# Gated long convolution with generated filters, beside a squared-ReLU feed-forward

A Trainium2 kernel in raw Bass, and a series of changes to it. Each change is traced through the code, then its result is given.

The kernel runs four stages: `setup_stage` prepares filters and weights, `project_stage` normalises and projects `x`, `mix_stage` runs the long convolution beside the feed-forward layer, and `output_stage` applies the gate, projects and adds the sum. `project_stage` walks 16 chunks of 512 rows: the tensor engine transposes a chunk into the PSUM buffer `pT`, the scalar engine copies it to `xnT` and to the high part `xn[0]`, and the vector engine subtracts to get the low part `xn[1]`. `mix_stage` walks 64 channel groups, with convolution tiles loaded into two alternating buffers by the sync engine and, by run-time flags, middle tiles `Tmid` and far tiles added. Every engine has its own instruction stream, and counting semaphores, most with thresholds computed from the chunk or group number, order one engine against another.

## The inputs

The reference program's inputs, by name, type and shape:

~~~text
L0_attn_x: float32 [4, 2048, 256]
L0_attn_in_proj_w: float32 [256, 768]
L0_attn_in_proj_b: float32 [768]
L0_attn_out_proj_w: float32 [256, 256]
L0_attn_out_proj_b: float32 [256]
L0_attn_freqs: float32 [2, 3]
L0_attn_mlp_w1: float32 [2, 7, 64]
L0_attn_mlp_b1: float32 [2, 64]
L0_attn_mlp_w2: float32 [2, 64, 64]
L0_attn_mlp_b2: float32 [2, 64]
L0_attn_mlp_w3: float32 [2, 64, 256]
L0_attn_mlp_b3: float32 [2, 256]
L0_attn_decay: float32 [2, 256]
L0_attn_conv_w: float32 [2, 3, 1, 256]
L0_attn_conv_b: float32 [2, 256]
L0_attn_gate_w: float32 [2, 256, 256]
L0_attn_gate_b: float32 [2, 256]
L0_ffn_fast_b: float32 [16, 16]
L0_ffn_w_fc: float32 [1024, 256]
L0_ffn_w_proj: float32 [256, 1024]
L0_ffn_u: float32 [1024, 16]
L0_ffn_v: float32 [16, 256]
L0_ffn_gate: float32 []
~~~

## The kernel

This version passes the check below. Parts that the changes do not touch are left out, as marked.

~~~python
from contextlib import ExitStack
import concourse.bass as bass
from concourse import mybir
F32 = mybir.dt.float32
F32R = mybir.dt.float32r
I32 = mybir.dt.int32
ALU = mybir.AluOpType
ACT = mybir.ActivationFunctionType
AX = mybir.AxisListType
P = 128
B, L, D = 4, 2048, 256
KT = D // P
HID, RANK = 1024, 16
HT = HID // P
ORDERS, FO, EMB = 2, 64, 3
CH = 512
TT = CH // P
CPB = L // CH
NCH = B * CPB
NA = L // P
BW = 64
SIDES = P // BW
SLOTS_V = D // SIDES
TB = CH // BW
NB = L // BW
PADDED = BW - 1 + L
NEAR = 5
MID = 2
FARS = (NB - NEAR - MID) // NEAR
MID_FROM = (NEAR - 1) * BW + 1
FAR_FROM = (NEAR + MID - 1) * BW + 1
GC = 8
PAIR = GC // SIDES // SIDES
GROUPS = ORDERS * D // GC
GPI = D // GC // (NCH // ORDERS)
ITERS = NCH // ORDERS
ROUND = 12582912.0
TWO_PI = 6.283185
LEAST_NORMAL = 1.17549435e-38
SLOTS = 4
TIME_ROW = 64
def setup_stage(nc, hbm, ident, bv_row, flag, V, GC1, Wv, Win, Wgate, eps, half, load_first, norm):
    (in_w, in_b, out_b, freqs, w1, b1, w2, b2, w3, b3, decay, gate_w, fast_b, w_fc, w_proj, u, v, gate,
     filters, fc_hi, fc_lo, proj_t, scales) = hbm
    with ExitStack() as ctx:
        def sb(name, shape, dt=F32):
            return ctx.enter_context(nc.sbuf_tensor(name, shape, dt))
        def sem(name):
            return ctx.enter_context(nc.semaphore(name))
# ... lines 50 to 96 left out
        ps = ctx.enter_context(nc.psum_tensor("ps_setup", [P, 8, 512], F32))
# ... lines 98 to 100 left out
        FREQ_LOADS, RANK_LOADS, FILTER_LOADS, PROJ_LOADS, TERN_LOADS = 4, 4, 11, 5, 2
# ... lines 102 to 118 left out
            def load(dst, src, s):
                sp.dma_start(dst, src).then_inc(s, 16)
# ... lines 121 to 178 left out
        def _(pool):
            pool.iota(jint, [[1, L]], base=0, channel_multiplier=0).then_inc(iota_ready, 1)
            pool.iota(prow[:, :], [[0, 1]], base=0, channel_multiplier=1).then_inc(iota_ready, 1)
            pool.memset(ident[:, :], 0.0).then_inc(ident_zero, 1)
            pool.wait_ge(ident_zero, 1)
            pool.affine_select(out=ident[:, :], in_=ident[:, :], compare_op=ALU.not_equal, fill=1.0, base=0,
                               pattern=[[-1, P]], channel_multiplier=1).then_inc(ident_ready, 1)
            pool.memset(eps[:, :], 1e-5).then_inc(eps_ready, 1)
            pool.memset(half[:, :], -0.5).then_inc(eps_ready, 1)
            pool.wait_ge(eps_ready, 2)
            rstd(pool, 0, True)
            normalise(pool, 0, 0)
        @block.vector
        def _(dve):
# ... lines 193 to 239 left out
            def filter_tile(w):
# ... lines 241 to 243 left out
                dve.scalar_tensor_tensor(out=hT[:, w, :], in0=features[:, ::-1] if w < KT else features,
                                         scalar=b3s[:, w:w + 1], in1=hT[:, w, :], op0=ALU.add, op1=ALU.mult).then_inc(h_ready, 1)
                dve.wait_ge(h_ready, w + 1)
                for i, (first, end) in enumerate(((MID_FROM, FAR_FROM), (FAR_FROM, L))):
# ... lines 248 to 265 left out
            dve.tensor_tensor(weff_lo[:, :, :].rearrange("p k h -> p (k h)"), upper,
                              weff_hi[:, :, :].bitcast(F32).rearrange("p k h -> p (k h)"), ALU.subtract).then_inc(weff_lo_ready, 1)
            dve.wait_ge(srow_mm, 1)
            dve.tensor_copy(srow[:, :], ps[:, 4, 0:D]).then_inc(srow_ready, 1)
# ... lines 270 to 278 left out
        def _(act):
            act.wait_ge(uT_mm, 1)
            act.activation(uT[:, :], ps[0:RANK, 0:2, :].rearrange("p a b -> p (a b)"), ACT.Copy).then_inc(rank_ready, 1)
            act.wait_ge(m1_mm, 1)
            act.activation(m1[:, :], ps[0:RANK, 2, 0:D], ACT.Identity, scale=gcol[0:RANK, :]).then_inc(rank_ready, 1)
            act.wait_ge(t_ready, 1)
            act.activation(enc[TIME_ROW:TIME_ROW + 1, :], t[TIME_ROW:TIME_ROW + 1, :], ACT.Copy).then_inc(t_row_ready, 1)
            act.wait_ge(angle_ready, 1)
            act.activation(enc[0:TIME_ROW, :], enc[0:TIME_ROW, :], ACT.Sin, scale=TWO_PI).then_inc(enc_ready, 1)
            def window(w):
                act.activation(hT[:, w, :], t[:, ::-1] if w < KT else t, ACT.Exp, scale=ndec[:, w:w + 1]).then_inc(win_ready, 1)
            act.wait_ge(ndec_ready, 1)
            window(0)
            window(1)
            act.wait_ge(l1_mm, 1)
            act.activation(h1, lower, ACT.Gelu, bias=b1s[:, :]).then_inc(h1_ready, 1)
            act.wait_ge(proj_in, 16 * PROJ_LOADS)
            act.activation(Win[0][:, :, :], win_f[:, :, :], ACT.Copy).then_inc(hi_ready, 1)
            act.wait_ge(l2_mm, 1)
            act.activation(h2, lower, ACT.Gelu, bias=b2s[:, :]).then_inc(h2_ready, 1)
            act.activation(Wgate[0][:, :, :], gw_f[:, :, :], ACT.Copy).then_inc(hi_ready, 1)
            window(2)
            window(3)
            act.wait_ge(weff_mm, 1)
            act.activation(weff_hi[:, :, :].rearrange("p k h -> p (k h)"), upper, ACT.Copy).then_inc(weff_hi_ready, 1)
            act.wait_ge(projT_mm, 1)
            act.activation(projT, lower, ACT.Copy).then_inc(proj_ready, 1)
        @block.tensor
        def _(pe):
# ... lines 308 to 358 left out
def wait_alone(eng, sem, value, passed):
    eng.wait_ge(sem, value)
    eng.sem_inc(passed, 1)
# ... lines 362 to 365 left out
def norm_steps(xt, norms, eps, half, x_loaded, stat_done, aggr_done, rstd_step, xn_ready, dve_passed, pool_passed):
    stats, mv, ve, rs, nt = norms[:, :, 0:6], norms[:, :, 6:8], norms[:, :, 8], norms[:, :, 9], norms[:, :, 10]
    def statistics(dve, c, c0, first=False):
        if not first:
            dve.wait_ge(xn_ready, c)
        dve.wait_ge(x_loaded[c0 % 2], (c - c0 % 2) * 8 + 16)
        for i in range(TT):
            dve.bn_stats(stats[:, i, :], xt[c0 % 2][:, i, :]).then_inc(stat_done, 1)
        for i in range(TT):
            wait_alone(dve, stat_done, 4 * c + i + 1, dve_passed)
            dve.bn_aggr(mv[:, i, :], stats[:, i, :]).then_inc(aggr_done, 1)
    def rstd(pool, c, first=False):
# ... lines 378 to 384 left out
        pool.wait_ge(rstd_step, r + 2)
        pool.tensor_tensor(nt, rs, rs, ALU.mult).then_inc(rstd_step, 1)
        pool.wait_ge(rstd_step, r + 3)
        pool.tensor_tensor(nt, nt, ve, ALU.mult).then_inc(rstd_step, 1)
        wait_alone(pool, rstd_step, r + 4, pool_passed)
        pool.tensor_scalar(nt, nt, -0.5, 1.5, ALU.mult, ALU.add).then_inc(rstd_step, 1)
        pool.wait_ge(rstd_step, r + 5)
        pool.tensor_tensor(rs, rs, nt, ALU.mult).then_inc(rstd_step, 1)
    def normalise(pool, c, c0):
        wait_alone(pool, rstd_step, 6 * c + 6, pool_passed)
# ... lines 395 to 401 left out
def project_stage(nc, x, xnT_hbm, gc2_hbm, ident, bv_row, V, GC1, Wv, Win, Wgate, eps, xt, x_loaded, xn_ready, norm, taps, bias_in, gc2_saved):
    with ExitStack() as ctx:
        def sb(name, shape, dt=F32):
            return ctx.enter_context(nc.sbuf_tensor(name, shape, dt))
        def sem(name):
            return ctx.enter_context(nc.semaphore(name))
# ... lines 408 to 416 left out
        pT = ctx.enter_context(nc.psum_tensor("pT", [P, KT, CH], F32))
        pn = ctx.enter_context(nc.psum_tensor("pn", [P, TB, SLOTS_V], F32))
        pc = ctx.enter_context(nc.psum_tensor("pc", [P, 4, CH], F32))
# ... lines 420 to 447 left out
        def batch(eng, s, s0):
            return s // CPB if isinstance(s, int) else batch_of[eng.engine] + s0 // CPB
        def blocks(row):
            return row.rearrange("p (b j) -> p b j", j=BW)
        def mixed(c):
# ... lines 453 to 459 left out
        def _(sp):
            sp.sem_inc(gc2_saved, 16)
            def load_x(c, c0):
                sp.dma_start(xt[c0 % 2][:, :, :], x_tile(x, c)).then_inc(x_loaded[c0 % 2], 16)
            def step(s, s0):
                front, ahead, back = has(s0)
                if s0 + 3 < NCH:
                    wait_alone(sp, xT_mm, s + 2, sp_passed)
                    load_x(s + 3, s0 + 3)
                if ahead:
                    for part, done in ((0, xn_hi_done), (1, xn_split)):
                        wait_alone(sp, done, s + 2, sp_passed)
                        sp.dma_start(xnT_hbm[part, bass.ds(s + 1, 1)].rearrange("c p k t -> (c p) k t"),
                                     xn[part][:, :, :].bitcast(F32)).then_inc(xn_saved[part], 16)
                if back:
                    wait_alone(sp, gc_done, 4 * s + 4, sp_passed)
                    sp.dma_start(gc2_hbm[bass.ds(s - 1, 1)].rearrange("c p k t -> (c p) k t"), xc[:, KT:2 * KT, :]).then_inc(gc2_saved, 16)
            steps(sp, step)
            for part in range(2):
                sp.wait_ge(xn_saved[part], 16 * NCH)
        @block.gpsimd
        def _(pool):
            def step(s, s0):
                if s0 + 2 < NCH:
                    rstd(pool, s + 2)
                    normalise(pool, s + 2, s0 + 2)
            steps(pool, step)
        @block.vector
        def _(dve):
# ... lines 489 to 491 left out
            def step(s, s0):
# ... lines 493 to 507 left out
                def tap(c, k_, before, done):
                    if back:
                        dve.wait_ge(before, 4 * s - 4 + c + 1)
                        dve.scalar_tensor_tensor(out=mixed(c), in0=tapped(ctrl[1 - par], c, k_), scalar=kw[:, c, k_:k_ + 1],
                                                 in1=mixed(c), op0=ALU.mult, op1=ALU.add).then_inc(done, 1)
                def low(c):
                    if back:
                        dve.wait_ge(xc_hi_done, 4 * s - 4 + c + 1)
                        dve.tensor_tensor(blocks(xcs[c // KT][1][:, c % KT, :]), mixed(c), blocks(xcs[c // KT][0][:, c % KT, :].bitcast(F32)),
                                          ALU.subtract).then_inc(xc_split, 1)
                def gated(c):
                    dve.wait_ge(gate_done, 4 * s - 4 + c + 1)
                    dve.tensor_tensor(mixed(c), blocks(pc[:, c, :]), mixed(c), ALU.mult).then_inc(gc_done, 1)
                if s0 >= 0:
                    halo(0)
# ... lines 523 to 537 left out
                if front:
                    dve.wait_ge(v_mm, s + 1)
                    dve.tensor_tensor(V[:, :, bass.ds(batch(dve, s, s0), 1), TB * k:TB * k + TB].rearrange("p c n a -> p c (n a)"),
                                      pn[:, :, :].rearrange("p i c -> p c i"),
                                      bv_row[:, :].unsqueeze(2).broadcast_to([P, SLOTS_V, TB]), ALU.add).then_inc(v_stored, 1)
                if back:
                    gated(0)
                    gated(1)
                if ahead:
                    dve.wait_ge(xnT_done, s + 2)
                    dve.wait_ge(xn_hi_done, s + 2)
                    if s0 >= 0:
                        dve.wait_ge(xn_saved[1], 16 * s + 16)
                    dve.tensor_tensor(xn[1][:, :, :], xnT[:, :, :], xn[0][:, :, :].bitcast(F32), ALU.subtract).then_inc(xn_split, 1)
                if s0 + 2 < NCH:
                    statistics(dve, s + 2, s0 + 2)
                if back:
                    gated(2)
                    gated(3)
            steps(dve, step)
        @block.scalar
        def _(act):
            act.activation(table[:, :], eps[:, 0:1], ACT.Sigmoid)
            act.wait_ge(bias_in, 16 * 11)
            def step(s, s0):
                front, ahead, back = has(s0)
                par = s0 % 2
                def control(c):
                    if front:
                        act.wait_ge(ctrl_mm, 4 * s + c + 1)
                        act.activation(ctrl[par][:, c, 1:CH + 1], pc[:, c, ::-1] if c < KT else pc[:, c, :], ACT.Identity, bias=cb[:, c:c + 1]).then_inc(ctrl_copied, 1)
                def first_tap(c):
                    if back:
# ... lines 571 to 573 left out
                def high(c):
                    if back:
                        act.wait_ge(xc_ready, 4 * s + c + 1)
                        act.activation(blocks(xcs[c // KT][0][:, c % KT, :]), mixed(c), ACT.Copy).then_inc(xc_hi_done, 1)
                def sigmoid(c):
                    act.wait_ge(gate_mm, 4 * s + c + 1)
                    act.activation(pc[:, c, :], pc[:, c, :], ACT.Sigmoid, bias=gb[:, c:c + 1]).then_inc(gate_done, 1)
# ... lines 581 to 597 left out
                first_tap(3)
                high(2)
                high(3)
                if back:
                    sigmoid(0)
                    sigmoid(1)
                if ahead:
                    act.wait_ge(xT_mm, s + 2)
                    if s0 >= 0:
                        act.wait_ge(v_mm, s + 1)
                        act.wait_ge(xn_split, s + 1)
                    act.activation(xnT[:, :, :], pT[:, :, :], ACT.Copy).then_inc(xnT_done, 1)
                    if s0 >= 0:
                        act.wait_ge(xn_saved[0], 16 * s + 16)
                    act.activation(xn[0][:, :, :], pT[:, :, :], ACT.Copy).then_inc(xn_hi_done, 1)
                if back:
                    sigmoid(2)
                    sigmoid(3)
                    act.wait_ge(gcT_mm, s + 1)
                    pk = (s0 - 1) % 4
                    act.activation(GC1[:, :, bass.ds(batch(act, s - 1, s0 - 1), 1), TB * pk:TB * pk + TB].rearrange("p c n a -> p c (n a)"),
                                   pn[:, :, :].rearrange("p i c -> p c i"), ACT.Copy).then_inc(gc1_stored, 1)
            steps(act, step)
        @block.tensor
        def _(pe):
# ... lines 623 to 625 left out
            def step(s, s0):
                front, ahead, back = has(s0)
                if front:
                    pe.wait_ge(xn_split, s + 1)
                    for c in range(4):
                        if s0 >= 1:
# ... lines 632 to 637 left out
                    if s0 >= 1:
                        pe.wait_ge(gc1_stored, s)
                    pe.wait_ge(xnT_done, s + 1)
                    for i in range(TB):
                        ts = slice(i * BW, (i + 1) * BW)
                        for k in range(KT):
                            for side in range(SIDES):
                                last = pe.matmul(pn[side * BW:(side + 1) * BW, i, :].rearrange("p (h c) -> p h c", h=KT),
                                                 xnT[:, k, ts], Wv_sides[:, k, :, side, :], start=(k == 0), stop=(k == KT - 1))
                    last.then_inc(v_mm, 1)
                def gates(o):
                    pe.wait_ge(xc_split, 4 * s - 4 + KT * o + KT)
# ... lines 650 to 656 left out
                            ws = slice(co * P, (co + 1) * P)
                            last = split_mm(pe, pc[:, c, :], (Wgate[0][:, KT * o + k, ws], Wgate[1][:, KT * o + k, ws]),
                                            (xcs[o][0][:, k, :], xcs[o][1][:, k, :]), k == 0, k == KT - 1)
                        last.then_inc(gate_mm, 1)
                if back:
                    gates(0)
                if ahead:
                    pe.wait_ge(xn_ready, s + 2)
                    if s0 >= 0:
                        pe.wait_ge(xnT_done, s + 1)
                        pe.wait_ge(xn_hi_done, s + 1)
                    for k in range(KT):
                        for i in range(TT):
                            last = pe.transpose(pT[:, k, i * P:(i + 1) * P], xt[(s0 + 1) % 2][:, i, k * P:(k + 1) * P], ident[:, :])
                    last.then_inc(xT_mm, 1)
                if back:
                    gates(1)
                    pe.wait_ge(gc_done, 4 * s + KT)
                    if front:
                        pe.wait_ge(v_stored, s + 1)
# ... lines 677 to 682 left out
def mix_stage(nc, load_output, xf_saved, gc2_saved, x, filters, fc_hi, fc_lo, proj_t, xnT_hbm, xf_hbm, out_b, scales, flag, V, GC1):
    with ExitStack() as ctx:
        def sb(name, shape, dt=F32):
            return ctx.enter_context(nc.sbuf_tensor(name, shape, dt))
        def sem(name):
            return ctx.enter_context(nc.semaphore(name))
        wfc = [sb("wfc_hi", [P, KT, HID], F32R), sb("wfc_lo", [P, KT, HID], F32R)]
        wproj = sb("wproj", [P, HT, D], F32R)
        T = [sb(f"T{i}", [P, SIDES * PAIR, NEAR * BW]) for i in range(2)]
# ... lines 692 to 700 left out
        py = [ctx.enter_context(nc.psum_tensor(f"py{i}", [P, SIDES, 2 * PAIR, B, NB], F32)) for i in range(2)]
        pf = [ctx.enter_context(nc.psum_tensor(f"pf{i}", [P, CH], F32)) for i in range(2)]
        pp = ctx.enter_context(nc.psum_tensor("pp", [P, TT, D], F32))
        w_in = [sem("fc_hi_in"), sem("fc_lo_in"), sem("proj_in")]
        bo_in, srow_in = sem("bo_in"), sem("srow_in")
        sp_passed, pool_passed, pe_passed = sem("sp_passed"), sem("pool_passed"), sem("pe_passed")
        T_loaded = [sem(f"T_loaded{i}") for i in range(2)]
        group_mm, window_done = sem("group_mm"), sem("window_done")
        far_loaded, far_used = sem("far_loaded"), sem("far_used")
        y_out = sem("y_out")
        mid_loaded = [sem(f"mid_loaded{i}") for i in range(2)]
        xn_loaded = sem("xn_loaded")
        xb_loaded, xb_biased = sem("xb_loaded"), sem("xb_biased")
        scaled = sem("scaled")
        xf_ready = sem("xf_ready")
        fc_mm = sem("fc_mm")
        relu_done = sem("relu_done")
        sq_done, r_hi_done = sem("sq_done"), sem("r_hi_done")
        r_split = sem("r_split")
        proj_mm = sem("proj_mm")
# ... lines 721 to 726 left out
            with eng.Fori(0, ITERS) as m:
                body(m, m + ITERS * order)
        def lags(order, A0, count):
            return BW * (NB - A0 - count) if order == 0 else BW * A0
        def channels(m, g):
            return m * (GPI * PAIR) + g * PAIR
        @block.sync
        def _(sp):
            sp.sem_inc(group_mm, 2)
            for i in range(2):
                sp.sem_inc(mid_loaded[i], 16 * SIDES)
            tail = sp.value_load(flag[0:1, 0:1], min_val=0, max_val=1)
            def loads(order, far):
                def body(m, it):
                    for g in range(GPI):
                        G = it * GPI + g
                        def load(buf, A0, count, s):
                            first = lags(order, A0, count)
                            for side in range(SIDES):
                                row = channels(m, g) * SIDES + (order * D + side * SLOTS_V)
                                sp.dma_start(buf[side * BW:(side + 1) * BW], hankel[:, bass.ds(row, SIDES * PAIR), first:first + count * BW]).then_inc(s, 16)
                        wait_alone(sp, group_mm, G + 1, sp_passed)
                        load(T[g % 2], 0, NEAR, T_loaded[g % 2])
                        middle = sp.value_load(flag[0:1, bass.ds(G + 1, 1)], min_val=0, max_val=1)
                        with sp.If(middle > 0):
                            load(Tmid[g % 2], NEAR, MID, mid_loaded[g % 2])
                        with sp.Else():
                            wait_alone(sp, mid_loaded[g % 2], it * (GPI * 8 * SIDES) + (g // 2 + 1) * (16 * SIDES), sp_passed)
                            sp.sem_inc(mid_loaded[g % 2], 16 * SIDES)
                        if far:
                            wait_alone(sp, group_mm, G + 2, sp_passed)
                            for j in range(FARS):
                                load(T[1 - g % 2], NEAR + MID + NEAR * j, NEAR, far_loaded)
                                wait_alone(sp, far_used, G * FARS + (j + 1), sp_passed)
                groups(sp, order, body)
            with sp.If(tail > 0):
                for order in range(ORDERS):
                    loads(order, True)
            with sp.Else():
                for order in range(ORDERS):
                    loads(order, False)
            sp.wait_ge(y_out, GROUPS // ORDERS + 2)
            sp.wait_ge(xf_saved, 16 * SLOTS)
            load_output(sp)
        @block.gpsimd
        def _(pool):
            x_tiles = x.rearrange("n (q i p) d -> (n q) p i d", i=TT, p=P)
            def load_xn(c, i):
                for part in range(2):
                    pool.dma_start(xm[part][:, i, :, :].bitcast(F32), xnT_hbm[part, bass.ds(c, 1)].rearrange("c p k t -> (c p) k t")).then_inc(xn_loaded, 16)
            def load_xb(it, first=False):
                if not first:
                    wait_alone(pool, xf_saved, it * 16, pool_passed)
                pool.dma_start(xb[:, :, :], x_tiles[bass.ds(it, 1)].rearrange("c p i d -> (c p) i d")).then_inc(xb_loaded, 16)
                wait_alone(pool, xb_loaded, it * 16 + 16, pool_passed)
                pool.tensor_tensor(xb[:, :, :], xb[:, :, :], bo_row[:, :].unsqueeze(1).broadcast_to([P, TT, D]), ALU.add).then_inc(xb_biased, 1)
            def save_xf(it):
                wait_alone(pool, xf_ready, it + 2, pool_passed)
                pool.dma_start(xf_hbm[bass.ds(it, 1)].rearrange("c p i d -> (c p) i d"), xb[:, :, :]).then_inc(xf_saved, 16)
            load_xn(0, 0)
            pool.dma_start(bo_row[:, :], bass.AP(out_b.tensor, 0, [[0, P], [1, D]])).then_inc(bo_in, 16)
            pool.dma_start(srow[:, :], bass.AP(scales.tensor, 0, [[0, P], [1, D]])).then_inc(srow_in, 16)
            pool.wait_ge(xn_loaded, 32)
            load_xn(1, 1)
            pool.wait_ge(bo_in, 16)
            load_xb(0, True)
            with pool.Fori(0, NCH // 2 - 1) as pair:
                for i in range(2):
                    c = pair * 2 + (1 + i)
                    wait_alone(pool, fc_mm, c * HT + HT, pool_passed)
                    wait_alone(pool, xn_loaded, c * 32 + 32, pool_passed)
                    load_xn(c + 1, i)
                    save_xf(c - 1)
                    load_xb(c)
            save_xf(NCH - 2)
            load_xb(NCH - 1)
            save_xf(NCH - 1)
        @block.vector
        def _(dve):
            dve.wait_ge(gc2_saved, 16 * NCH + 16)
            dve.sem_inc(y_out, 2)
            dve.sem_inc(r_split, 2)
            dve.wait_ge(srow_in, 16)
            def finish(it):
                dve.wait_ge(proj_mm, it * HT + HT + 2)
                dve.tensor_tensor(pp[:, :, :], pp[:, :, :], srow[:, :].unsqueeze(1).broadcast_to([P, TT, D]), ALU.mult).then_inc(scaled, 1)
                dve.wait_ge(scaled, it + 1)
                dve.wait_ge(xb_biased, it + 1)
                dve.tensor_tensor(xb[:, :, :], pp[:, :, :], xb[:, :, :], ALU.add).then_inc(xf_ready, 1)
            def body(m, it, order):
                for g in range(GPI):
                    for j in range(2):
                        uu = it * HT + (2 * g + j)
                        dve.wait_ge(relu_done, uu + 3)
                        dve.tensor_tensor(r[j][:, :], r[j][:, :], r[j][:, :], ALU.mult).then_inc(sq_done, 1)
                        dve.wait_ge(r_hi_done, uu + 1)
                        dve.tensor_tensor(r_lo[j][:, :], r[j][:, :], r_hi[j][:, :].bitcast(F32), ALU.subtract).then_inc(r_split, 1)
                    G = it * GPI + g
                    out = Vs[:, :, bass.ds(channels(m, g), PAIR), :]
                    y = py[g % 2][:, :, 0:PAIR, :, :].rearrange("p r l n a -> p r l (n a)")
                    dve.wait_ge(group_mm, G + 3)
                    if order == 0:
                        dve.tensor_tensor(out, y, Gs[:, :, bass.ds(channels(m, g), PAIR), :], ALU.mult).then_inc(y_out, 1)
                    else:
                        dve.tensor_copy(out, y).then_inc(y_out, 1)
                finish(it)
            for order in range(ORDERS):
                groups(dve, order, lambda m, it: body(m, it, order))
        @block.scalar
        def _(act):
            for i, (dst, src) in enumerate(((wfc[0], fc_hi), (wfc[1], fc_lo), (wproj, proj_t))):
                act.dma_start(dst[:, :, :].bitcast(F32), src).then_inc(w_in[i], 16)
            act.sem_inc(relu_done, 2)
            def window(order, m, it, g):
                G = it * GPI + g
                act.wait_ge(group_mm, G + 1)
                if order:
                    act.wait_ge(y_out, G - GROUPS // ORDERS + 3)
                act.activation(vwin[g % 2][:, :, :, :, :].rearrange("p b l n a -> p b l (n a)"),
                               Vs[:, :, bass.ds(channels(m, g), PAIR), :], ACT.Copy).then_inc(window_done, 1)
            def activate(it, m):
                uu, j = it * HT + m, m % 2
                act.wait_ge(fc_mm, uu + HT + 1)
                act.wait_ge(r_split, uu + 1)
                act.activation(r[j][:, :], pf[j][:, :], ACT.Relu).then_inc(relu_done, 1)
                act.wait_ge(sq_done, uu + 1)
                act.wait_ge(proj_mm, uu + 1)
                act.activation(r_hi[j][:, :], r[j][:, :], ACT.Copy).then_inc(r_hi_done, 1)
            def body(order, m, it, last):
                for g in range(GPI):
                    if g < GPI - 1:
                        window(order, m, it, g + 1)
                    elif not last:
                        window(order, m + 1, it + 1, 0)
                    elif order < ORDERS - 1:
                        window(order + 1, 0, it + 1, 0)
                    activate(it, 2 * g)
                    activate(it, 2 * g + 1)
            window(0, 0, 0, 0)
            for order in range(ORDERS):
                with act.Fori(0, ITERS - 1) as m:
                    body(order, m, m + ITERS * order, False)
                body(order, ITERS - 1, ITERS * order + ITERS - 1, True)
        @block.tensor
        def _(pe):
# ... lines 872 to 897 left out
            def mixed(order, far):
                def body(m, it):
                    for g in range(GPI):
                        G = it * GPI + g
                        def conv(tile, l, A0, count):
                            for A in range(A0, A0 + count):
                                j = A - A0 if order else A0 + count - 1 - A
                                for side in range(SIDES):
                                    rows = slice(side * BW, (side + 1) * BW)
                                    for q in range(SIDES):
                                        last = pe.matmul(py[g % 2][q * BW:(q + 1) * BW, side, l, :, A:NB],
                                                         tile[rows, q * PAIR + l, j * BW:(j + 1) * BW],
                                                         vwin[g % 2][rows, q, l, :, 0:NB - A],
                                                         start=(l == 0 and A == 0), stop=True, skip_group_check=True)
                            return last
                        pe.wait_ge(y_out, G + 1)
                        pe.wait_ge(window_done, G + 1)
                        wait_alone(pe, T_loaded[g % 2], it * (GPI * 8 * SIDES) + (g // 2 + 1) * (16 * SIDES), pe_passed)
                        conv(T[g % 2], 0, 0, NEAR)
                        middle = pe.value_load(flag[0:1, bass.ds(G + 1, 1)], min_val=0, max_val=1)
                        with pe.If(middle > 0):
                            wait_alone(pe, mid_loaded[g % 2], it * (GPI * 8 * SIDES) + (g // 2 + 2) * (16 * SIDES), pe_passed)
                            for l in range(PAIR):
                                conv(Tmid[g % 2], l, NEAR, MID)
                        for j in range(FARS if far else 0):
                            wait_alone(pe, far_loaded, G * (16 * SIDES * FARS) + 16 * SIDES * (j + 1), pe_passed)
                            for l in range(PAIR):
                                last = conv(T[1 - g % 2], l, NEAR + MID + NEAR * j, NEAR)
                            last.then_inc(far_used, 1)
                        fc(it, 2 * g, m % 2)
                        if g > 0:
                            proj(it, 2 * g - 1)
                        fc(it, 2 * g + 1, m % 2)
                        conv(T[g % 2], 1, 0, NEAR).then_inc(group_mm, 1)
                        proj(it, 2 * g)
                    proj(it, HT - 1)
# ... lines 934 to 940 left out
def output_stage(nc, out, load_gates, load_sum, xf_saved, ident, V, gc2, xf, wo, gc2_loaded, xf_loaded, wo_in):
    with ExitStack() as ctx:
        def sb(name, shape, dt=F32):
            return ctx.enter_context(nc.sbuf_tensor(name, shape, dt))
        def sem(name):
            return ctx.enter_context(nc.semaphore(name))
        ys = [sb(f"ys{i}", [P, TB, SLOTS_V]) for i in range(2)]
        yg = [sb(f"yg{i}", [P, KT, CH]) for i in range(2)]
        ygs = [[sb(f"yg_{part}{i}", [P, KT, CH], F32R) for part in ("hi", "lo")] for i in range(2)]
        wos = [sb("wo_hi", [P, KT, D], F32R), sb("wo_lo", [P, KT, D], F32R)]
        pT = [ctx.enter_context(nc.psum_tensor(f"pyT{i}", [P, TB, KT, BW], F32)) for i in range(2)]
        po = [ctx.enter_context(nc.psum_tensor(f"po{i}", [P, TT, D], F32)) for i in range(2)]
        sp_passed, pool_passed = sem("sp_passed"), sem("pool_passed")
        wo_hi_ready, wo_split = sem("wo_hi_ready"), sem("wo_split")
        ys_ready = sem("ys_ready")
        yT_mm = sem("yT_mm")
        yg_ready = sem("yg_ready")
        yg_hi_done, yg_split = sem("yg_hi_done"), sem("yg_split")
        out_mm = sem("out_mm")
        out_ready = sem("out_ready")
# ... lines 961 to 972 left out
        def _(sp):
            sp.wait_ge(xf_saved, 16 * NCH)
            def gates(c, j):
                wait_alone(sp, yg_ready, c - SLOTS + 3, sp_passed)
                load_gates(sp, c, j)
            def sums(c, j):
                wait_alone(sp, out_saved[j], (c - j) * (16 // SLOTS), sp_passed)
                load_sum(sp, c, j)
            for c in (SLOTS, SLOTS + 1):
                gates(c, c % SLOTS)
            with sp.Fori(1, NCH // SLOTS - 1) as m:
                for j in range(SLOTS):
                    gates(m * SLOTS + (j + 2), (j + 2) % SLOTS)
                    sums(m * SLOTS + j, j)
            for c in range(NCH - SLOTS, NCH):
                if c + 2 < NCH:
                    gates(c + 2, (c + 2) % SLOTS)
                sums(c, c % SLOTS)
        @block.gpsimd
        def _(pool):
            with pool.Fori(0, NCH // SLOTS) as m:
                for j in range(SLOTS):
                    c = m * SLOTS + j
                    wait_alone(pool, out_ready, c + 3, pool_passed)
                    pool.dma_start(out_tiles[bass.ds(c, 1)].rearrange("c p i d -> (c p) i d"), xf[j]).then_inc(out_saved[j], 16)
            for j in range(SLOTS):
                pool.wait_ge(out_saved[j], 16 * NCH // SLOTS)
        @block.scalar
        def _(act):
            def stage(n, k):
                act.activation(ys[k % 2][:, :, :].rearrange("p i c -> p c i"),
                               V[:, :, bass.ds(n, 1), TB * k:TB * k + TB].rearrange("p c n a -> p c (n a)"),
                               ACT.Copy).then_inc(ys_ready, 1)
            def high(c, i):
                act.wait_ge(yg_ready, c + 3)
                act.wait_ge(out_mm, c + 1)
                act.activation(ygs[i][0][:, :, :], yg[i][:, :, :], ACT.Copy).then_inc(yg_hi_done, 1)
            stage(0, 0)
            stage(0, 1)
            act.wait_ge(wo_in, 16 * KT)
            act.activation(wos[0][:, :, :], wo, ACT.Copy).then_inc(wo_hi_ready, 1)
            with act.Fori(0, B - 1) as n:
                for k in range(CPB):
                    c = n * CPB + k
                    act.wait_ge(yT_mm, c + 1)
                    stage(n + (k + 2) // CPB, (k + 2) % CPB)
                    high(c, k % 2)
            for k in range(CPB):
                c = NCH - CPB + k
                if c + 2 < NCH:
                    act.wait_ge(yT_mm, c + 1)
                    stage(B - 1, k + 2)
                high(c, k % 2)
        @block.vector
        def _(dve):
            dve.sem_inc(yg_ready, 2)
            dve.sem_inc(out_ready, 2)
            dve.sem_inc(out_mm, 2)
            def blocks(rows):
                return rows.rearrange("p k (t j) -> p k t j", j=BW)
            def gated(c, j):
                dve.wait_ge(yT_mm, c + 1)
                dve.wait_ge(gc2_loaded[j], (c - j) * (16 * KT // SLOTS) + 16 * KT)
                dve.tensor_tensor(blocks(yg[j % 2][:, :, :]), pT[j % 2][:, :, :, :].rearrange("p t k j -> p k t j"), blocks(gc2[j]), ALU.mult).then_inc(yg_ready, 1)
            def low(c, j):
                i = j % 2
                dve.wait_ge(yg_hi_done, c + 1)
                dve.tensor_tensor(ygs[i][1][:, :, :], yg[i][:, :, :], ygs[i][0][:, :, :].bitcast(F32), ALU.subtract).then_inc(yg_split, 1)
            def summed(c, j):
                dve.wait_ge(out_mm, c + 3)
                dve.wait_ge(xf_loaded[j], (c - j) * (16 // SLOTS) + 16)
                dve.tensor_tensor(xf[j], po[j % 2][:, :, :], xf[j], ALU.add).then_inc(out_ready, 1)
            def body(c, j):
                gated(c, j)
                if not isinstance(c, int) or c >= 2:
                    summed(c - 2, (j + 2) % SLOTS)
                low(c, j)
                if isinstance(c, int) and c == 0:
                    dve.wait_ge(wo_hi_ready, 1)
                    dve.tensor_tensor(wos[1][:, :, :], wo, wos[0][:, :, :].bitcast(F32), ALU.subtract).then_inc(wo_split, 1)
            chunks(dve, body, 2)
            for c in (NCH - 2, NCH - 1):
                summed(c, c % SLOTS)
        @block.tensor
        def _(pe):
            def transposed(c, j):
                i = j % 2
                pe.wait_ge(ys_ready, c + 1)
                pe.wait_ge(yg_ready, c + 1)
                for t in range(TB):
                    last = pe.transpose(pT[i][:, t, :, :].rearrange("p k j -> p (k j)"), ys[i][:, t, :], ident[:, :])
                last.then_inc(yT_mm, 1)
            def projected(c, j):
                i = j % 2
                pe.wait_ge(yg_split, c + 1)
                pe.wait_ge(out_ready, c + 1)
                for t in range(TT):
                    ts = slice(t * P, (t + 1) * P)
                    for k in range(KT):
                        last = split_mm(pe, po[i][:, t, :], (ygs[i][0][:, k, ts], ygs[i][1][:, k, ts]),
                                        (wos[0][:, k, :], wos[1][:, k, :]), k == 0, k == KT - 1)
                last.then_inc(out_mm, 1)
            def body(c, j):
                transposed(c, j)
                if not isinstance(c, int) or c >= 1:
                    projected(c - 1, (j + SLOTS - 1) % SLOTS)
            transposed(0, 0)
            pe.wait_ge(wo_split, 1)
            transposed(1, 1)
            projected(0, 0)
            with pe.Fori(0, NCH // SLOTS - 1) as m:
                for j in range(SLOTS):
                    body(m * SLOTS + (2 + j), (2 + j) % SLOTS)
            for c in (NCH - 2, NCH - 1):
                body(c, c % SLOTS)
            projected(NCH - 1, (NCH - 1) % SLOTS)
def conv_ffn_kernel(nc, x, in_w, in_b, out_w, out_b, freqs, w1, b1, w2, b2, w3, b3, decay, conv_w, conv_b,
                    gate_w, gate_b, fast_b, w_fc, w_proj, u, v, gate, out):
    filters = nc.dram_tensor("filters", [ORDERS * D, PADDED], F32).ap()
    fc_hi = nc.dram_tensor("fc_hi", [P, KT, HID], F32).ap()
    fc_lo = nc.dram_tensor("fc_lo", [P, KT, HID], F32).ap()
    proj_t = nc.dram_tensor("proj_t", [P, HT, D], F32).ap()
    xnT_hbm = nc.dram_tensor("xnT_hbm", [2, NCH, P, KT, CH], F32).ap()
    gc2_hbm = nc.dram_tensor("gc2_hbm", [NCH, P, KT, CH], F32).ap()
    scales = nc.dram_tensor("scales", [1, D], F32).ap()
    xf_hbm = nc.dram_tensor("xf_hbm", [NCH, P, TT, D], F32).ap()
    with ExitStack() as ctx:
        def sb(name, shape, dt=F32):
            return ctx.enter_context(nc.sbuf_tensor(name, shape, dt))
# ... lines 1102 to 1105 left out
        V = sb("V", [P, SLOTS_V, B, NB])
        GC1 = sb("GC1", [P, SLOTS_V, B, NB])
        gc2_saved = ctx.enter_context(nc.semaphore("gc2_saved"))
        with ExitStack() as weights:
            Wv = weights.enter_context(nc.sbuf_tensor("win_v", [P, KT, D], F32))
            Win = [weights.enter_context(nc.sbuf_tensor(f"win_{part}", [P, KT, ORDERS * D], F32R)) for part in ("hi", "lo")]
            Wgate = [weights.enter_context(nc.sbuf_tensor(f"wgate_{part}", [P, ORDERS * KT, D], F32R)) for part in ("hi", "lo")]
            hbm = (in_w, in_b, out_b, freqs, w1, b1, w2, b2, w3, b3, decay, gate_w, fast_b, w_fc, w_proj, u, v, gate,
                   filters, fc_hi, fc_lo, proj_t, scales)
            xt = [weights.enter_context(nc.sbuf_tensor(f"xt{i}", [P, TT, D], F32)) for i in range(2)]
            taps = weights.enter_context(nc.sbuf_tensor("taps", [P, 4, 6], F32))
            norms = weights.enter_context(nc.sbuf_tensor("norms", [P, TT, 11], F32))
            x_loaded = [weights.enter_context(nc.semaphore(f"x_loaded{i}")) for i in range(2)]
            stat_done, aggr_done, rstd_step, xn_ready = (weights.enter_context(nc.semaphore(n)) for n in ("stat_done", "aggr_done", "rstd_step", "xn_ready"))
            dve_passed, pool_passed = (weights.enter_context(nc.semaphore(n)) for n in ("dve_norm_passed", "pool_norm_passed"))
            norm = norm_steps(xt, norms, eps, half, x_loaded, stat_done, aggr_done, rstd_step, xn_ready, dve_passed, pool_passed)
            bias_in = weights.enter_context(nc.semaphore("bias_in"))
# ... lines 1123 to 1139 left out
        gc2_loaded, xf_loaded = ([ctx.enter_context(nc.semaphore(f"{n}{j}")) for j in range(SLOTS)] for n in ("gc2_loaded", "xf_loaded"))
        wo_in = ctx.enter_context(nc.semaphore("wo_in"))
        xf_saved = ctx.enter_context(nc.semaphore("xf_saved"))
        def load_gates(sp, c, j):
            saved = gc2_hbm[bass.ds(c, 1)].rearrange("c (s p) k t -> (c k) p s t", s=SIDES)
            for k in range(KT):
                sp.dma_start(gc2[j][k * BW:(k + 1) * BW], saved[k]).then_inc(gc2_loaded[j], 16)
        def load_sum(sp, c, j):
            sp.dma_start(xf[j], xf_hbm[bass.ds(c, 1)].rearrange("c p i d -> (c p) i d")).then_inc(xf_loaded[j], 16)
        def load_output(sp):
            sp.wait_ge(gc2_saved, 16 * NCH + 16)
            for k in range(KT):
                sp.dma_start(wo[k * BW:(k + 1) * BW], out_w.rearrange("(k s p) c -> k p s c", k=KT, s=SIDES)[k]).then_inc(wo_in, 16)
            for j in range(SLOTS):
                load_gates(sp, j, j)
# ... lines 1155 to 1157 left out
_INS = ["attn_x", "attn_in_proj_w", "attn_in_proj_b", "attn_out_proj_w", "attn_out_proj_b", "attn_freqs",
# ... lines 1159 to 1161 left out
def kernel(**inputs):
# ... lines 1163 to 1168 left out
    for name in _INS:
        a = _np.ascontiguousarray(inputs["L0_" + name])
        arrays[f"in_{name}"] = a
        args.append(nc.dram_tensor(f"in_{name}", a.shape, _mybir.dt.from_np(a.dtype), kind="ExternalInput").ap())
    args.append(nc.dram_tensor("out_0", (B, L, D), F32, kind="ExternalOutput").ap())
# ... lines 1174 to 1177 left out
~~~

## The check

Each version is built for the chip and then run in the instruction-level simulator with its race detector on. The run must end, and the outputs must be finite and agree with the reference within bounds. A version can fail by a data race (a PSUM bank conflict among them), a semaphore race, a deadlock, NaN or inf, wrong values, a read of memory that it has not written, or a refusal by the build. The simulator fills memory that was never written with NaN and refuses most reads of bytes that still belong to an earlier tile.

## Change 1, to the kernel above

~~~diff
--- before.py
+++ after.py
@@ -604,12 +604,11 @@
                 if ahead:
                     act.wait_ge(xT_mm, s + 2)
                     if s0 >= 0:
-                        act.wait_ge(v_mm, s + 1)
-                        act.wait_ge(xn_split, s + 1)
-                    act.activation(xnT[:, :, :], pT[:, :, :], ACT.Copy).then_inc(xnT_done, 1)
-                    if s0 >= 0:
                         act.wait_ge(xn_saved[0], 16 * s + 16)
                     act.activation(xn[0][:, :, :], pT[:, :, :], ACT.Copy).then_inc(xn_hi_done, 1)
+                    if s0 >= 0:
+                        act.wait_ge(v_mm, s + 1)
+                    act.activation(xnT[:, :, :], pT[:, :, :], ACT.Copy).then_inc(xnT_done, 1)
                 if back:
                     sigmoid(2)
                     sigmoid(3)
@@ -663,8 +662,8 @@
                 if ahead:
                     pe.wait_ge(xn_ready, s + 2)
                     if s0 >= 0:
+                        pe.wait_ge(xn_split, s + 1)
                         pe.wait_ge(xnT_done, s + 1)
-                        pe.wait_ge(xn_hi_done, s + 1)
                     for k in range(KT):
                         for i in range(TT):
                             last = pe.transpose(pT[:, k, i * P:(i + 1) * P], xt[(s0 + 1) % 2][:, i, k * P:(k + 1) * P], ident[:, :])
~~~

The scalar engine now fills `xn[0]` before `xnT` and drops its `xn_split` wait, while the tensor engine waits on `xn_split` in place of `xn_hi_done` before its transposes. Two things are to be checked: whether every reader of the previous chunk's `xn[0]` and `xnT` has finished before `act` overwrites them, and whether both copies out of `pT` have finished before the transposes rewrite it.

In the step for `s` the scalar engine writes chunk `s + 1`. Chunk `s` of `xn[0]` is read by the sync engine's save, which `act.wait_ge(xn_saved[0], 16 * s + 16)` covers at 16 per chunk. It is also read by the subtraction into `xn[1]`, which reads `xnT` too. The wait on `xT_mm` for `s + 2` covers that one: the transposes carrying this count stand behind `pe.wait_ge(xn_split, s + 1)`. Matmuls issued earlier under `front` are covered as well, since matmuls finish in program order, and `act.wait_ge(v_mm, s + 1)` names the readers of `xnT` directly. Every reader is done before its buffer is overwritten.

The transposes of chunk `s + 1` rewrite `pT` after `xnT_done` and `xn_split` both reach `s + 1`. The first is the second copy of chunk `s`. The second comes from a subtraction that itself waited for `xn_hi_done` to reach `s + 1`, which is the first copy. Both copies have therefore left `pT`. That subtraction belongs to the step before, so the new wait closes no circle.

Verdict: it passes the check.

Result: the version passed the check.

## Change 2, to the kernel above

~~~diff
--- before.py
+++ after.py
@@ -708,7 +708,7 @@
         group_mm, window_done = sem("group_mm"), sem("window_done")
         far_loaded, far_used = sem("far_loaded"), sem("far_used")
         y_out = sem("y_out")
-        mid_loaded = [sem(f"mid_loaded{i}") for i in range(2)]
+        mid_loaded = sem("mid_loaded")
         xn_loaded = sem("xn_loaded")
         xb_loaded, xb_biased = sem("xb_loaded"), sem("xb_biased")
         scaled = sem("scaled")
@@ -733,8 +733,7 @@
         @block.sync
         def _(sp):
             sp.sem_inc(group_mm, 2)
-            for i in range(2):
-                sp.sem_inc(mid_loaded[i], 16 * SIDES)
+            sp.sem_inc(mid_loaded, 16 * SIDES)
             tail = sp.value_load(flag[0:1, 0:1], min_val=0, max_val=1)
             def loads(order, far):
                 def body(m, it):
@@ -749,10 +748,10 @@
                         load(T[g % 2], 0, NEAR, T_loaded[g % 2])
                         middle = sp.value_load(flag[0:1, bass.ds(G + 1, 1)], min_val=0, max_val=1)
                         with sp.If(middle > 0):
-                            load(Tmid[g % 2], NEAR, MID, mid_loaded[g % 2])
+                            load(Tmid[g % 2], NEAR, MID, mid_loaded)
                         with sp.Else():
-                            wait_alone(sp, mid_loaded[g % 2], it * (GPI * 8 * SIDES) + (g // 2 + 1) * (16 * SIDES), sp_passed)
-                            sp.sem_inc(mid_loaded[g % 2], 16 * SIDES)
+                            wait_alone(sp, mid_loaded, G * (16 * SIDES) + 16 * SIDES, sp_passed)
+                            sp.sem_inc(mid_loaded, 16 * SIDES)
                         if far:
                             wait_alone(sp, group_mm, G + 2, sp_passed)
                             for j in range(FARS):
@@ -916,7 +915,7 @@
                         conv(T[g % 2], 0, 0, NEAR)
                         middle = pe.value_load(flag[0:1, bass.ds(G + 1, 1)], min_val=0, max_val=1)
                         with pe.If(middle > 0):
-                            wait_alone(pe, mid_loaded[g % 2], it * (GPI * 8 * SIDES) + (g // 2 + 2) * (16 * SIDES), pe_passed)
+                            wait_alone(pe, mid_loaded, G * (16 * SIDES) + 32 * SIDES, pe_passed)
                             for l in range(PAIR):
                                 conv(Tmid[g % 2], l, NEAR, MID)
                         for j in range(FARS if far else 0):
@@ -948,7 +947,7 @@
         yg = [sb(f"yg{i}", [P, KT, CH]) for i in range(2)]
         ygs = [[sb(f"yg_{part}{i}", [P, KT, CH], F32R) for part in ("hi", "lo")] for i in range(2)]
         wos = [sb("wo_hi", [P, KT, D], F32R), sb("wo_lo", [P, KT, D], F32R)]
-        pT = [ctx.enter_context(nc.psum_tensor(f"pyT{i}", [P, TB, KT, BW], F32)) for i in range(2)]
+        pT = [ctx.enter_context(nc.psum_tensor(f"pyT{i}", [P, KT, CH], F32)) for i in range(2)]
         po = [ctx.enter_context(nc.psum_tensor(f"po{i}", [P, TT, D], F32)) for i in range(2)]
         sp_passed, pool_passed = sem("sp_passed"), sem("pool_passed")
         wo_hi_ready, wo_split = sem("wo_hi_ready"), sem("wo_split")
@@ -1028,12 +1027,10 @@
             dve.sem_inc(yg_ready, 2)
             dve.sem_inc(out_ready, 2)
             dve.sem_inc(out_mm, 2)
-            def blocks(rows):
-                return rows.rearrange("p k (t j) -> p k t j", j=BW)
             def gated(c, j):
                 dve.wait_ge(yT_mm, c + 1)
                 dve.wait_ge(gc2_loaded[j], (c - j) * (16 * KT // SLOTS) + 16 * KT)
-                dve.tensor_tensor(blocks(yg[j % 2][:, :, :]), pT[j % 2][:, :, :, :].rearrange("p t k j -> p k t j"), blocks(gc2[j]), ALU.mult).then_inc(yg_ready, 1)
+                dve.tensor_tensor(yg[j % 2][:, :, :], pT[j % 2][:, :, :], gc2[j], ALU.mult).then_inc(yg_ready, 1)
             def low(c, j):
                 i = j % 2
                 dve.wait_ge(yg_hi_done, c + 1)
@@ -1060,7 +1057,7 @@
                 pe.wait_ge(ys_ready, c + 1)
                 pe.wait_ge(yg_ready, c + 1)
                 for t in range(TB):
-                    last = pe.transpose(pT[i][:, t, :, :].rearrange("p k j -> p (k j)"), ys[i][:, t, :], ident[:, :])
+                    last = pe.transpose(pT[i][:, :, t * BW:(t + 1) * BW], ys[i][:, t, :], ident[:, :])
                 last.then_inc(yT_mm, 1)
             def projected(c, j):
                 i = j % 2
~~~

The change merges the two `mid_loaded` semaphores into one counted by `G`, and lays out `pT` in `output_stage` as `[P, KT, CH]`. Two things are to be checked: whether `mid_loaded` reaching the tensor engine's threshold proves that group `G`'s own `Tmid` loads have landed, and whether each transpose's output `pT[i][:, :, t * BW:(t + 1) * BW]` lies within the PSUM region one instruction may write.

`sp.sem_inc(mid_loaded, 16 * SIDES)` gives 32, and each group adds 32, through two DMAs of 16 when its flag is set. For group 4 the tensor engine waits for 4 * 32 + 64 = 192, and groups 0 to 3 leave 160. `group_mm` starts at 2, so the sync engine may start group 5 at 6, when groups 0 to 3 are finished and group 4 is still running. With `tail` 0 and both flags set, no wait on `mid_loaded` separates the two groups' `Tmid` loads. The Trainium skill's page "DMA: Bandwidth & Descriptors" states that a DMA's engines post their increments independently and that completion is not FIFO per issuing engine. Some of group 5's increments can help lift 160 to 192 while `Tmid[0]` is still landing, so the count does not prove group 4's loads.

A row of `pT[i]` is 512 fp32, one 2 KiB bank, so each transpose writes 64 columns in each of two banks, where one matmul instruction may target one. This second fault lies in `output_stage`, which uses the `V` that `mix_stage` writes, so the run meets the wait first.

Verdict: it fails with a semaphore race.

Result: the version failed with a semaphore race.

~~~text
SemaphoreRace: PE (I-8954) waits for semaphore $198 mid_loaded >= 1376, which can be met by SP (I-4423) (incremented it to 1360), SP (I-4428) (incremented it to 1376) and also by SP (I-4479) (incremented it to 1392), SP (I-4484) (incremented it to 1408): on hardware the wait may pass after either.
~~~

## Change 3, to the kernel above

~~~diff
--- before.py
+++ after.py
@@ -544,11 +544,10 @@
                     gated(0)
                     gated(1)
                 if ahead:
-                    dve.wait_ge(xnT_done, s + 2)
                     dve.wait_ge(xn_hi_done, s + 2)
                     if s0 >= 0:
                         dve.wait_ge(xn_saved[1], 16 * s + 16)
-                    dve.tensor_tensor(xn[1][:, :, :], xnT[:, :, :], xn[0][:, :, :].bitcast(F32), ALU.subtract).then_inc(xn_split, 1)
+                    dve.tensor_tensor(xn[1][:, :, :], pT[:, :, :], xn[0][:, :, :].bitcast(F32), ALU.subtract).then_inc(xn_split, 1)
                 if s0 + 2 < NCH:
                     statistics(dve, s + 2, s0 + 2)
                 if back:
~~~

The vector engine's subtraction into `xn[1]` now reads `pT` directly instead of `xnT`, and its wait on `xnT_done` is removed. Two things are to be checked: whether the tensor engine's next transposes into `pT` are held until that subtraction has read it, and whether `xn_hi_done` alone ensures that `pT` is complete and no other engine is using its banks during the read.

The subtraction for chunk `s` brings `xn_split` to `s + 1`. In the step for `s`, the tensor engine passes `pe.wait_ge(xn_split, s + 1)` under `front` before it reaches the transposes of chunk `s + 1` under `ahead`. Those transposes are the next writes of `pT`, so the subtraction has finished its read before they start.

In this order the scalar engine copies `pT` to `xnT` first and to `xn[0]` second, and `xn_hi_done` is carried by the second copy. The Trainium skill's page "PSUM — Partial Sum Buffer" gives the scalar engine a strict FIFO queue, so the count `s + 2` stands behind both of its reads of `pT`. Both followed `act.wait_ge(xT_mm, s + 2)`, so `pT` is complete. The scalar engine next touches `pT` after the following transposes, which are held by `xn_split`. The two banks of `pT` are thus free of other engines during the read. `pT` is the instruction's only PSUM input, the other being `xn[0]` in SBUF, and it holds the values that `xnT` copied.

Verdict: it passes the check.

Result: the version passed the check.

## Change 4, on top of change 1

~~~diff
--- before.py
+++ after.py
@@ -707,7 +707,7 @@
         group_mm, window_done = sem("group_mm"), sem("window_done")
         far_loaded, far_used = sem("far_loaded"), sem("far_used")
         y_out = sem("y_out")
-        mid_loaded = [sem(f"mid_loaded{i}") for i in range(2)]
+        mid_loaded = sem("mid_loaded")
         xn_loaded = sem("xn_loaded")
         xb_loaded, xb_biased = sem("xb_loaded"), sem("xb_biased")
         scaled = sem("scaled")
@@ -732,8 +732,7 @@
         @block.sync
         def _(sp):
             sp.sem_inc(group_mm, 2)
-            for i in range(2):
-                sp.sem_inc(mid_loaded[i], 16 * SIDES)
+            sp.sem_inc(mid_loaded, 16 * SIDES)
             tail = sp.value_load(flag[0:1, 0:1], min_val=0, max_val=1)
             def loads(order, far):
                 def body(m, it):
@@ -748,10 +747,10 @@
                         load(T[g % 2], 0, NEAR, T_loaded[g % 2])
                         middle = sp.value_load(flag[0:1, bass.ds(G + 1, 1)], min_val=0, max_val=1)
                         with sp.If(middle > 0):
-                            load(Tmid[g % 2], NEAR, MID, mid_loaded[g % 2])
+                            load(Tmid[g % 2], NEAR, MID, mid_loaded)
                         with sp.Else():
-                            wait_alone(sp, mid_loaded[g % 2], it * (GPI * 8 * SIDES) + (g // 2 + 1) * (16 * SIDES), sp_passed)
-                            sp.sem_inc(mid_loaded[g % 2], 16 * SIDES)
+                            wait_alone(sp, mid_loaded, G * (16 * SIDES) + 16 * SIDES, sp_passed)
+                            sp.sem_inc(mid_loaded, 16 * SIDES)
                         if far:
                             wait_alone(sp, group_mm, G + 2, sp_passed)
                             for j in range(FARS):
@@ -915,7 +914,7 @@
                         conv(T[g % 2], 0, 0, NEAR)
                         middle = pe.value_load(flag[0:1, bass.ds(G + 1, 1)], min_val=0, max_val=1)
                         with pe.If(middle > 0):
-                            wait_alone(pe, mid_loaded[g % 2], it * (GPI * 8 * SIDES) + (g // 2 + 2) * (16 * SIDES), pe_passed)
+                            wait_alone(pe, mid_loaded, G * (16 * SIDES) + 32 * SIDES, pe_passed)
                             for l in range(PAIR):
                                 conv(Tmid[g % 2], l, NEAR, MID)
                         for j in range(FARS if far else 0):
@@ -947,7 +946,7 @@
         yg = [sb(f"yg{i}", [P, KT, CH]) for i in range(2)]
         ygs = [[sb(f"yg_{part}{i}", [P, KT, CH], F32R) for part in ("hi", "lo")] for i in range(2)]
         wos = [sb("wo_hi", [P, KT, D], F32R), sb("wo_lo", [P, KT, D], F32R)]
-        pT = [ctx.enter_context(nc.psum_tensor(f"pyT{i}", [P, TB, KT, BW], F32)) for i in range(2)]
+        pT = [ctx.enter_context(nc.psum_tensor(f"pyT{i}", [P, KT, CH], F32)) for i in range(2)]
         po = [ctx.enter_context(nc.psum_tensor(f"po{i}", [P, TT, D], F32)) for i in range(2)]
         sp_passed, pool_passed = sem("sp_passed"), sem("pool_passed")
         wo_hi_ready, wo_split = sem("wo_hi_ready"), sem("wo_split")
@@ -1027,12 +1026,10 @@
             dve.sem_inc(yg_ready, 2)
             dve.sem_inc(out_ready, 2)
             dve.sem_inc(out_mm, 2)
-            def blocks(rows):
-                return rows.rearrange("p k (t j) -> p k t j", j=BW)
             def gated(c, j):
                 dve.wait_ge(yT_mm, c + 1)
                 dve.wait_ge(gc2_loaded[j], (c - j) * (16 * KT // SLOTS) + 16 * KT)
-                dve.tensor_tensor(blocks(yg[j % 2][:, :, :]), pT[j % 2][:, :, :, :].rearrange("p t k j -> p k t j"), blocks(gc2[j]), ALU.mult).then_inc(yg_ready, 1)
+                dve.tensor_tensor(yg[j % 2][:, :, :], pT[j % 2][:, :, :], gc2[j], ALU.mult).then_inc(yg_ready, 1)
             def low(c, j):
                 i = j % 2
                 dve.wait_ge(yg_hi_done, c + 1)
@@ -1059,7 +1056,7 @@
                 pe.wait_ge(ys_ready, c + 1)
                 pe.wait_ge(yg_ready, c + 1)
                 for t in range(TB):
-                    last = pe.transpose(pT[i][:, t, :, :].rearrange("p k j -> p (k j)"), ys[i][:, t, :], ident[:, :])
+                    last = pe.transpose(pT[i][:, :, t * BW:(t + 1) * BW], ys[i][:, t, :], ident[:, :])
                 last.then_inc(yT_mm, 1)
             def projected(c, j):
                 i = j % 2
~~~

The change replaces the per-parity `mid_loaded` pair with one semaphore counted by `G`, and makes `output_stage` transpose into a `[P, KT, CH]` `pT`. Two things are to be checked: whether each transpose's output `pT[i][:, :, t * BW:(t + 1) * BW]` fits the PSUM banks one instruction may address, and whether the count awaited on `mid_loaded` can be reached only once group `G`'s `Tmid` is fully loaded.

`pT[i]` now has rows of `CH` = 512 fp32, which is 2048 bytes or one PSUM bank, and `KT` = 2 such rows. The slice `pT[i][:, :, t * BW:(t + 1) * BW]` takes 64 columns of each row, so each transpose writes into two banks. One matmul instruction can target only one bank. This is a fault, but it lies in `output_stage`, which transposes the `V` that `mix_stage` produces.

In `mix_stage` the semaphore starts at 32 and gains 32 per group. For group 8 the tensor engine waits for 8 * 32 + 64 = 320, and groups 0 to 7 leave 288. `group_mm` starts at 2, so group 9's loads may be issued at 10, with groups 0 to 7 finished and group 8 running. If `tail` is 0 and both groups take the `If` branch, four `Tmid` DMAs of 16 increments each can be in flight on one semaphore. Their engines finish independently, so a mixture of the two groups' increments can make 320 before group 8's data is in `Tmid[0]`. The run meets this wait first, and it can pass on the wrong loads.

Verdict: it fails with a semaphore race.

Result: the version failed with a semaphore race.

~~~text
SemaphoreRace: PE (I-8947) waits for semaphore $198 mid_loaded >= 1376, which can be met by SP (I-4416) (incremented it to 1360), SP (I-4421) (incremented it to 1376) and also by SP (I-4472) (incremented it to 1392), SP (I-4477) (incremented it to 1408): on hardware the wait may pass after either.
~~~
